# A change to a kernel

A Trainium2 kernel in raw Bass. Each change is traced through the code before it is run; then its result is given, and at the end why.

## The inputs

From the reference program:

~~~python
kernel_name = 'mk_hybrid_d1_jaxref_r8_f1d7cb'
~~~

The reference program's inputs, by name, type and shape:

~~~text
L0_attn_a_hidden_states: float32 [1, 2048, 256]
L0_attn_a_Wq: float32 [256, 384]
L0_attn_a_Wk: float32 [256, 384]
L0_attn_a_Wv: float32 [256, 384]
L0_attn_a_Wa: float32 [256, 6]
L0_attn_a_Wb: float32 [256, 6]
L0_attn_a_Wg: float32 [256, 384]
L0_attn_a_Wo: float32 [384, 256]
L0_attn_a_conv_q: float32 [384, 4]
L0_attn_a_conv_k: float32 [384, 4]
L0_attn_a_conv_v: float32 [384, 4]
L0_attn_a_rms_w: float32 [64]
L0_attn_b_Wq: float32 [256, 256]
L0_attn_b_Wkv: float32 [256, 64]
L0_attn_b_Wk: float32 [64, 256]
L0_attn_b_Wv: float32 [64, 256]
L0_attn_b_Wo: float32 [256, 256]
L0_ffn_gate_up_proj: float32 [8, 352, 256]
L0_ffn_down_proj: float32 [8, 256, 176]
L0_ffn_router_w: float32 [8, 256]
~~~

## The kernel

This version passes the check below. Parts that the changes do not touch are left out, as marked.

~~~python
from contextlib import ExitStack
import numpy as np
import concourse.bass as bass
from concourse import mybir
P = 128
F32 = mybir.dt.float32
F32R = mybir.dt.float32r
BF16 = mybir.dt.bfloat16
I32 = mybir.dt.int32
U32 = mybir.dt.uint32
ALU = mybir.AluOpType
ACT = mybir.ActivationFunctionType
AX = mybir.AxisListType
T, D = 2048, 256
KD = D // P
CH = 512
NCH = T // CH
TPC = CH // P
PAD = 4
EPS = 1e-5
HA, HV, TAPS = 6, 64, 4
UNITS = 2
VT, GT = 4, 3
NE, FH = 8, 176
FK = FH // 2
SLOT_TILES = 23
HB, HD = 16, 16
LAT = 64
PERSIST = 16
WIN = PERSIST + 2 * P
HG = HB // 2
STK = 3 * HD
# ... lines 33 to 35 left out
def now(it, k=1, n=1):
    return (it + 1) * n + k
def before(it, k=1, n=1):
    return it * n + k
def build(nc, t, out):
    ctx = ExitStack()
    with ctx:
        def sb(name, shape, dt=F32):
            return ctx.enter_context(nc.sbuf_tensor(name, shape, dt))
        def sem(name):
            return ctx.enter_context(nc.semaphore(name))
# ... lines 47 to 51 left out
        xTh = sb("xTh", [P, KD, PAD + T], F32R)
        xTl = sb("xTl", [P, KD, PAD + T], F32R)
        xn = sb("xn", [P, T // P, D])
# ... lines 55 to 65 left out
        def xcols(it, t0=0, n=TPC):
# ... lines 67 to 126 left out
        rec_ctx, prep = ExitStack(), ExitStack()
# ... lines 128 to 186 left out
        with ExitStack() as at_ctx:
            at = AttentionConstants(nc, at_ctx, t, sem)
# ... lines 189 to 193 left out
def recurrence_weights(nc, ctx, prep, t, sem):
    def sb(name, shape, dt=F32):
        return ctx.enter_context(nc.sbuf_tensor(name, shape, dt))
# ... lines 197 to 207 left out
    def pb(name, shape, dt=F32):
        return prep.enter_context(nc.sbuf_tensor(name, shape, dt))
# ... lines 210 to 232 left out
        for dst, src in loads:
# ... lines 234 to 272 left out
def recurrence(nc, octx, ctx, wts, x, xn, xTh, xTl, yT, psY, bank, tl, credit, tail_stats_dve, tail_xn_dve, tail_split_dve,
               tail_pool, tail_pe, tail_act, osem, ident, minus_half, m):
    wfh, wfl, wvh, wvl, wgh, wgl, woh, wol, wabh, wabl, sel, selr, headsum, convv, rmsw, sscale = wts
    with ctx:
        def sb(name, shape, dt=F32):
            return ctx.enter_context(nc.sbuf_tensor(name, shape, dt))
        sem = osem
# ... lines 280 to 332 left out
        with nc.Block() as block:
# ... lines 334 to 524 left out
            def _(dve):
# ... lines 526 to 543 left out
                def taps(it, j):
                    for i in range(VT):
                        src = vraw[:, i, PAD - TAPS + 1 + j:PAD - TAPS + 1 + j + CH]
# ... lines 547 to 651 left out
class Routed:
    def __init__(self, nc, octx, t, sem):
        def sb(name, shape, dt=F32):
            return octx.enter_context(nc.sbuf_tensor("f_" + name, shape, dt))
        TH = T // P // 2
        self.gu, self.wr = sb("wgu", [P, KD, NE * 2 * FH]), sb("wr", [P, KD, 2, NE], F32R)
        self.wd_in_dram = t["wd"]
# ... lines 659 to 668 stand in the diff
        self.prod = sb("prod", [P, 2, NE, TH])
        self.lv = sb("lv", [P, 2, TH])
# ... lines 671 to 683 left out
        self.small_in, self.w_in = sem("f_small_in"), sem("f_w_in")
        self.prep, self.filled = sem("f_prep"), sem("f_filled")
        self.lg_ready, self.pre_ready = sem("f_lg"), sem("f_pre")
        self.route, self.ex_done = sem("f_route"), sem("f_ex")
        self.sent = [sem("f_sent0"), sem("f_sent1")]
        self.y_out = [sem(f"f_y_out{i}") for i in range(YB)]
        self.got = [sem(f"f_got{i}") for i in range(GB)]
        self.mix_done, self.x_new = sem("f_mix"), sem("f_xnew")
# ... lines 692 to 699 stand in the diff
            sp.dma_start(self.gu[:, k], t["wgu"][k * P:(k + 1) * P]).then_inc(self.w_in, 16)
# ... lines 701 to 721 stand in the diff
NG = 2 * SLOT_TILES
TAKEN, RANKED, COPIED, EXPERTS_KNOWN, SLOTS_KNOWN, DIFF_KNOWN, SHARED = 2, 10, 12, 19, 29, 32, 35
# ... lines 724 to 727 left out
def unit_no(turn, c):
    return turn * NU + c
# ... lines 730 to 745 left out
class Routing:
# ... lines 747 to 818 left out
    def shares(self):
        dve, m, h = self.dve, self.m, self.h
        mine = slice(h * NTH, (h + 1) * NTH)
# ... lines 822 to 870 left out
def pe_unit_transposed(pe, m, xn, ident, psZ, c, users=1):
    pe.wait_ge(m.xn_done, c + 1)
    if c >= users:
        pe.wait_ge(m.xl_done, c - users + 1)
    for k in range(KD):
        mm = pe.transpose(psZ[:, k * P:(k + 1) * P], xn[:, c, k * P:(k + 1) * P], ident[:])
    mm.then_inc(m.xT_done, 1)
def act_unit_high(act, m, xTh, psZ, c):
    act.wait_ge(m.xT_done, c + 1)
    act.activation(xTh[:, :, c * P:(c + 1) * P], psZ[:, 0:D].rearrange("p (k c) -> p k c", k=KD), ACT.Copy).then_inc(m.xh_done, 1)
def dve_unit_low(dve, m, xTh, xTl, psZ, c):
    dve.wait_ge(m.xh_done, c + 1)
    dve.tensor_tensor(xTl[:, :, c * P:(c + 1) * P], psZ[:, 0:D].rearrange("p (k c) -> p k c", k=KD),
                      xTh[:, :, c * P:(c + 1) * P].bitcast(F32), ALU.subtract).then_inc(m.xl_done, 1)
def experts(nc, m, back, x, xn, xTh, xTl, stats, meanvar, vareps, rstd, minus_half, bank, osem, sems, ident, last,
            at=None, out=None, stored=None):
# ... lines 887 to 892 left out
    def sem(name):
        if name not in sems:
            sems[name] = osem("f_" + name)
        return sems[name]
# ... lines 897 to 903 stand in the diff
        hid = sb("hid", [P, 2, FH])
        hT = sb("hT", [FK, 2, 2 * P])
# ... lines 906 to 911 stand in the diff
        x_in = [sem(f"x_in{i}") for i in range(XB)]
# ... lines 913 to 927 left out
        with nc.Block() as block:
            @block.sync
            def _(sp):
                def load(j):
                    g = tiles(j)
                    sp.wait_ge(m.sent[j // NT], 256 * (turn + 1))
# ... lines 934 to 936 left out
                def store(j):
                    g = tiles(j)
                    sp.wait_ge(y_done, g + 1)
# ... lines 940 to 950 stand in the diff
                        at.load_last(sp)
                    if 0 <= s - 2 < G:
# ... lines 953 to 958 stand in the diff
                        sp.dma_start(out[c * P:(c + 1) * P], xblk(c)).then_inc(stored, 16)
                if last:
                    sp.wait_ge(stored, 16 * NU)
# ... lines 962 to 978 left out
            def _(pe):
# ... lines 980 to 1026 left out
                for s in range(STEPS):
                    if s < G:
                        gate_up(s)
                    if s == RANKS_AT:
                        pe_ranks(pe, m, turn, 1, psZ[:, P:2 * P])
# ... lines 1032 to 1035 left out
                    if 0 <= s - 2 < G:
                        down(s - 2)
# ... lines 1038 to 1044 stand in the diff
                    g = tiles(j)
                    act.wait_ge(tx_done, g + 1)
                    if g >= 2:
                        act.wait_ge(gu_done, g - 1)
                    act.activation(xt[:, g % 2], psX[:, 0:D], ACT.Copy).then_inc(xt_done, 1)
                def silu(j):
# ... lines 1051 to 1054 left out
                    act.activation(act_g[:, g % 2], psG[:, g % 2, 0:FH], ACT.Silu).then_inc(silu_done, 1)
                def y_copy(j):
# ... lines 1057 to 1060 left out
                    act.activation(yout[:, g % YB], psY[:, g % 2, 0:D], ACT.Copy).then_inc(y_done, 1)
                act_ratio(act, m, turn, 0)
                x_out(0)
                for s in range(STEPS):
# ... lines 1065 to 1071 left out
                        act_ratio(act, m, turn, 1)
                    if at is not None and s in WEIGHT_STEPS:
# ... lines 1074 to 1079 stand in the diff
                    g = tiles(j)
                    dve.wait_ge(silu_done, g + 1)
                    if g >= 2:
                        dve.wait_ge(th_done, g - 1)
                    dve.tensor_tensor(hid[:, g % 2], act_g[:, g % 2], psG[:, g % 2, FH:2 * FH], ALU.mult).then_inc(hid_done, 1)
                def hidden_out(j):
# ... lines 1086 to 1089 left out
                    dve.tensor_copy(hT[:, g % 2], psH[0:FK, g % 2, 0:2 * P]).then_inc(hT_done, 1)
# ... lines 1091 to 1102 left out
                for s in range(STEPS):
# ... lines 1104 to 1110 left out
                            dve_unit_stats(dve, m, stats, meanvar, xblk, AT[s])
                    if 0 <= s - 1 < G:
# ... lines 1113 to 1118 stand in the diff
                        second.compare_equal()
                        second.compare()
                    if s == 2:
                        second.choose()
                    if s == RANKS_AT + 1:
                        second.take_counts(psZ[:, P:2 * P])
# ... lines 1125 to 1182 left out
class AttentionConstants:
    names = ("bkv", "bq", "bk", "bv", "bo")
    def __init__(self, nc, ctx, t, osem):
        def sb(name, shape, dt=F32):
            return ctx.enter_context(nc.sbuf_tensor("b_" + name, shape, dt))
        def sem(name):
            return osem("b_" + name)
        shapes = {"bkv": [P, KD, LAT], "bq": [P, KD, D], "bk": [LAT, D], "bv": [LAT, D], "bo": [P, KD, D]}
        self.src = t
        self.wh = {n: sb(n + "h", shapes[n], F32R) for n in self.names}
        self.wl = {n: sb(n + "l", shapes[n], F32R) for n in self.names}
# ... lines 1194 to 1196 left out
        self.eye8 = sb("eye8", [P, HB // 2, PERSIST], BF16)
        self.later = sb("later", [P, P], I32)
        self.QS, self.KS = sb("QS", [P, HB // 2, 6 * P], F32R), sb("KS", [P, HB // 2, 6 * P], F32R)
# ... lines 1200 to 1205 stand in the diff
                    "bk": flat[0:LAT, 640:896], "bv": flat[0:LAT, 896:1152],
                    "bo": flat[:, 128:640].rearrange("p (k c) -> p k c", k=KD)}
    def load(self, sp):
        for n in self.names[:-1]:
            src = self.src[n].rearrange("(k p) m -> p k m", p=P) if n in ("bq", "bkv") else self.src[n]
            sp.dma_start(self.raw[n], src).then_inc(self.w_in[n], 16)
        sp.dma_start(self.maskf[:], self.src["bmask"]).then_inc(self.mask_in, 16)
        sp.dma_start(self.later[:], self.src["blater"]).then_inc(self.mask_in, 16)
    def load_last(self, sp):
        sp.wait_ge(self.wl_done, 2)
        sp.dma_start(self.raw["bo"], self.src["bo"].rearrange("(k p) m -> p k m", p=P)).then_inc(self.w_in["bo"], 16)
    def weight_high(self, act, i):
        n = self.names[i]
        act.wait_ge(self.w_in[n], 16)
        act.activation(self.wh[n][:], self.raw[n], ACT.Copy).then_inc(self.wh_done, 1)
    def weight_low(self, dve, i):
# ... lines 1222 to 1227 stand in the diff
        dve.tensor_copy(self.eye[:], ident[:]).then_inc(self.masks_done, 1)
        dve.tensor_copy(self.eye8[:], ident[:, 0:PERSIST].unsqueeze(1).broadcast_to([P, HB // 2, PERSIST])).then_inc(self.masks_done, 1)
    def pads(self, pool):
        for rows in (slice(32, 64), slice(96, 128)):
            pool.memset(self.KS[rows].bitcast(F32), 1.0).then_inc(self.k_pads, 1)
        for rows in (slice(32, 64), slice(96, 128)):
            pool.memset(self.QS[rows].bitcast(F32), 0.0).then_inc(self.q_pads, 1)
        pool.wait_ge(self.k_pads, 2)
        pool.wait_ge(self.q_pads, 2)
def attention(nc, at, routing, back, x, xn, xTh, xTl, stats, meanvar, vareps, rstd, minus_half, bank, sem, ident):
# ... lines 1238 to 1240 left out
    SLOTS = HB // 2
    NQUAD = SLOTS // 2
    HV1 = HD + 1
    CG = 32
    SCALE = HD ** -0.5
    LEAD = 2
    ctx = ExitStack()
    with ctx:
# ... lines 1249 to 1256 stand in the diff
        KPT = sb("KPT", [P, SLOTS, 2 * PERSIST])
# ... lines 1258 to 1267 left out
        on = sb("on", [P, D])
# ... lines 1269 to 1274 left out
        own_t = psT[:].rearrange("p h (i w k) -> p h i w k", i=2, w=2)
# ... lines 1276 to 1286 stand in the diff
        t_ready, e_done, kept = sem("b_t"), sem("b_e"), sem("b_kept")
# ... lines 1288 to 1293 left out
        ve_done, rstd_done = sem("b_ve"), sem("b_rstd")
        xn_done, xT_ready, xh_done, xl_done = sem("b_xn"), sem("b_xT"), sem("b_xh"), sem("b_xl")
# ... lines 1296 to 1307 left out
        RP = 3
# ... lines 1309 to 1315 left out
        for hc in range(1, NHC):
            PROJ[2 * hc - 2, 0] = ("lat", hc)
            PROJ[2 * hc - 2, 2] = ("q", hc)
            PROJ[2 * hc - 1, 0] = ("k", hc)
            PROJ[2 * hc - 1, 2] = ("v", hc)
# ... lines 1321 to 1339 stand in the diff
                        for blk, src in enumerate((qh, ql, qh)):
                            rows = slice(64 * half + HD * blk, 64 * half + HD * blk + HD)
                            sp.dma_start(QS[rows, :, ring2(hc)].bitcast(F32),
# ... lines 1343 to 1353 stand in the diff
                def max_rows(n):
                    sp.wait_ge(nmt_done, n + 1)
                    for half in range(2):
# ... lines 1357 to 1364 stand in the diff
                    c = i % 4 * CG
                    sp.dma_start(VP[i * PERSIST:(i + 1) * PERSIST, i // 4:NQUAD:2, c:c + HV1],
                                 V[0:PERSIST, 0].rearrange("p (g i) d -> p g i d", g=2)[:, :, i]).then_inc(vp_in, 16)
                for n in range(PERIODS):
                    if 0 <= n - 1 < NB:
                        max_rows(n - 1)
                    if n // 2 + 1 < NHC:
                        if n % 2 == 0:
                            stack_q(n // 2 + 1)
                        else:
                            stack_k(n // 2 + 1)
            @block.gpsimd
            def _(pool):
                pool.memset(V[:], 1.0).then_inc(v_ones, 1)
                for c in range(NTH, NTH + GB - 1):
                    pool_gather(pool, routing, back, 0, c)
                pool.memset(KP[:].bitcast(F32), 0.0).then_inc(kp_zero, 1)
                pool.memset(KPT[:], 0.0).then_inc(kp_zero, 1)
                pool.wait_ge(kp_zero, 2)
                def unit(c):
                    if c + GB - 1 < NU:
# ... lines 1386 to 1392 stand in the diff
                        pool.tensor_copy(KP[r:r + STK, :, half * PERSIST:(half + 1) * PERSIST],
                                         KS[r:r + STK, :, 0:PERSIST]).then_inc(kp_done, 1)
                        pool.tensor_copy(KPT[r:r + STK + 1, :, half * PERSIST:(half + 1) * PERSIST],
                                         KS[r:r + STK + 1, :, 0:PERSIST].bitcast(F32)).then_inc(kp_done, 1)
                    pool.wait_ge(kp_done, 4)
                def rstd_of(b):
                    pool.wait_ge(mv_done, b + 1)
                    if b == 0:
                        pool.wait_ge(routing.xn_done, NU)
# ... lines 1402 to 1404 left out
                    pool.tensor_tensor(rstd[:, 0:1], vareps[:, 0:1], minus_half[:, 0:1], ALU.pow).then_inc(rstd_done, 1)
                def keep(b, u):
                    pool.wait_ge(e_done, quad(b, u + 1))
                    halves_of = prob[:, quad(b, u) % RP].rearrange("p h (i w k) -> p (h i) w k", i=2, w=2)
                    if b > 0:
                        pool.affine_select(halves_of[:, :, 0], halves_of[:, :, 0], [[0, 4], [-1, P]], ALU.is_gt, 0.0,
# ... lines 1411 to 1418 stand in the diff
                        if (n, u) == (1, 0):
                            persistent_keys()
                        if u == 3 and 0 <= n - 4 < NB:
                            rstd_of(n - 4)
                        if 0 <= b < NB and u >= 1:
                            keep(b, u - 1)
                        for i, c in SEND.get((n, u), ()):
                            pool_scatter(pool, routing, xn, 1, 0, i, c)
                        if (n, u) in UNIT:
                            unit(UNIT[n, u])
            @block.tensor
            def _(pe):
# ... lines 1431 to 1438 left out
                def task(what, hc):
                    if what == "lat":
                        if hc == 0:
                            pe.wait_ge(wl_done, 1)
                        else:
                            pe.wait_ge(v_done, hc)
                        if hc == NHC // 2:
                            pe.wait_ge(routing.xl_done, NU)
                        project(psJ[0:LAT, 0:2 * P], "bkv", 0, LAT, hc).then_inc(lat_ready, 1)
                    elif what == "q":
                        if hc == 0:
                            pe.wait_ge(wl_done, 2)
                        pe.wait_ge(latl_done, hc + 1)
                        for g in range(KD):
                            mm = project(psJ[:, g * 2 * P:(g + 1) * 2 * P], "bq", g * P, (g + 1) * P, hc)
                        mm.then_inc(q_ready, 1)
                    elif what == "k":
                        if hc == 0:
                            pe.wait_ge(wl_done, 3)
                        pe.wait_ge(ql_done, hc + 1)
                        for g in range(KD):
                            for n, (w, z) in enumerate(((wh, lath), (wl, lath), (wh, latl))):
                                mm = pe.matmul(psJ[:, g * 2 * P:(g + 1) * 2 * P], w["bk"][:, g * P:(g + 1) * P], z[:],
                                               start=n == 0, stop=n == 2)
                        mm.then_inc(k_ready, 1)
                    else:
                        if hc == 0:
                            pe.wait_ge(wl_done, 4)
                        pe.wait_ge(kl_done, hc + 1)
                        for j in range(2):
                            for n, (w, z) in enumerate(((wh, lath), (wl, lath), (wh, latl))):
                                mm = pe.matmul(psJ[:, j * D:(j + 1) * D], z[:, j * P:(j + 1) * P], w["bv"][:],
                                               start=n == 0, stop=n == 2)
                        mm.then_inc(v_ready, 1)
                def scores(n, u):
# ... lines 1474 to 1486 left out
                    for i in range(2):
                        for half in range(2):
                            rows = slice(64 * half, 64 * half + STK)
# ... lines 1490 to 1513 left out
                def transposed(b, u):
# ... lines 1515 to 1522 left out
                    for i in range(2):
                        for w in range(2):
                            if b == 0 and w == 0:
                                continue
                            for half in range(2):
                                rows = slice(64 * half, 64 * half + 64)
# ... lines 1529 to 1590 left out
                def project_out(b):
                    pe.wait_ge(ol_done, b + 1)
                    if b == 0:
                        pe.wait_ge(wl_done, 5)
                    else:
                        pe.wait_ge(xl_done, b)
# ... lines 1597 to 1602 left out
                def tail_transposed(b):
                    pe.wait_ge(xn_done, b + 1)
                    for k in range(KD):
                        mm = pe.transpose(psY[:, D + k * P:D + (k + 1) * P], xn[:, b, k * P:(k + 1) * P], ident[:])
                    mm.then_inc(xT_ready, 1)
# ... lines 1608 to 1618 stand in the diff
                    for u in range(NSTEP):
                        if n < NB:
                            if u < NQUAD:
# ... lines 1622 to 1627 stand in the diff
                            if (n, u) == (ROUTED_AT + 1, 1):
                                pe.wait_ge(routing.route, routed(1, 0, COPIED))
                            if u > 0:
                                transposed(b, u - 1)
                            elif b >= 1:
# ... lines 1633 to 1635 left out
                        if 0 <= b < NB:
                            if u == 0 and ROUTED_AT <= n <= ROUTED_AT + 1:
                                pe.wait_ge(nmt_done, n)
                            if (n, u) == (ROUTED_AT, 0):
                                pe.wait_ge(xl_done, NTH)
# ... lines 1641 to 1664 left out
            def _(act):
                def task(what, hc):
                    if what == "lat":
                        act.wait_ge(lat_ready, hc + 1)
                        if hc > 0:
                            act.wait_ge(v_ready, hc)
                        act.activation(lath[:], psJ[0:LAT, 0:2 * P], ACT.Copy).then_inc(lath_done, 1)
                    elif what == "q":
                        act.wait_ge(q_ready, hc + 1)
                        if hc > 0:
                            act.wait_ge(q_in[(hc - 1) % 2], halves(hc - 1))
                        act.activation(qh[:].rearrange("p k c -> p (k c)"), psJ, ACT.Copy).then_inc(qh_done, 1)
                    elif what == "k":
                        act.wait_ge(k_ready, hc + 1)
                        if hc > 0:
                            act.wait_ge(k_in[(hc - 1) % 2], halves(hc - 1))
                        act.activation(kh[:].rearrange("p k c -> p (k c)"), psJ, ACT.Copy).then_inc(kh_done, 1)
                    else:
                        act.wait_ge(v_ready, hc + 1)
                        if hc == 0:
                            act.wait_ge(v_ones, 1)
                        if hc >= 3:
                            act.wait_ge(pv_done, quad(2 * hc - 4, NQUAD))
                        r = 2 * hc % RING
                        act.activation(V[:, r:r + 2, :, 0:HD],
                                       psJ.rearrange("p (j h d) -> p j h d", j=2, d=HD), ACT.Copy).then_inc(v_done, 1)
                def stack_k(hc, blk):
                    act.wait_ge(kl_done, hc + 1)
                    if hc >= 3:
                        act.wait_ge(t_ready, quad(2 * hc - 4, NQUAD))
                    rows = slice(64 + HD * blk, 64 + HD * blk + HD)
                    act.dma_start(KS[rows, :, ring2(hc)].bitcast(F32),
                                  (kh, kh, kl)[blk][64:128].bitcast(F32)).then_inc(k_in[hc % 2], 16)
                def expo(b, u):
                    act.wait_ge(t_ready, quad(b, u) + 1)
                    if quad(b, u) >= RP:
                        act.wait_ge(pv_done, quad(b, u) - RP + 1)
                    dst = prob[:, quad(b, u) % RP]
                    if b == 0:
                        ins = act.activation(dst.rearrange("p h (i w k) -> p h i w k", i=2, w=2)[:, :, :, 1],
                                             own_t[:, :, :, 1], ACT.Exp, scale=SCALE)
                    else:
                        ins = act.activation(dst, psT[:], ACT.Exp, scale=SCALE)
# ... lines 1708 to 1712 left out
                def values_out(b):
# ... lines 1714 to 1716 left out
                    act.activation(OT[:], psO, ACT.Copy).then_inc(ot_done, 1)
                def max_out(n):
# ... lines 1719 to 1721 left out
                    act.activation(nmT[:, n % 2], psM, ACT.Copy).then_inc(nmt_done, 1)
                def out_high(b):
# ... lines 1724 to 1727 left out
                    act.activation(oTh[:].rearrange("p k c -> p (k c)"), psY[:, 0:D], ACT.Copy).then_inc(oh_done, 1)
                def tail_high(b):
                    act.wait_ge(xT_ready, b + 1)
                    act.activation(xTh[:, :, b * P:(b + 1) * P], psY[:, D:2 * D].rearrange("p (k c) -> p k c", k=KD), ACT.Copy)\
                       .then_inc(xh_done, 1)
# ... lines 1733 to 1744 stand in the diff
                        if 0 <= b < NB:
                            if u > 0:
                                expo(b, u - 1)
                            elif b >= 1:
# ... lines 1749 to 1751 left out
                        if u == 0 and 0 <= n - 1 < NB:
                            max_out(n - 1)
                        if (n, u) in PROJ:
                            task(*PROJ[n, u])
                        if n % 2 == 1 and u in (1, 2) and n // 2 + 1 < NHC:
                            stack_k(n // 2 + 1, u)
                        if u == 4 and 0 <= n - 3 < NB:
                            out_high(n - 3)
                        if u == 4 and 0 <= n - 4 < NB:
                            tail_high(n - 4)
                        if (n, u) in UNIT_TURNED:
                            unit_high((n, u))
            @block.vector
            def _(dve):
                def task(what, hc):
                    if what == "lat":
                        dve.wait_ge(lath_done, hc + 1)
                        dve.tensor_tensor(latl[:], psJ[0:LAT, 0:2 * P], lath[:].bitcast(F32), ALU.subtract).then_inc(latl_done, 1)
                    elif what == "q":
                        dve.wait_ge(qh_done, hc + 1)
                        dve.tensor_tensor(ql[:].rearrange("p k c -> p (k c)"), psJ,
                                          qh[:].rearrange("p k c -> p (k c)").bitcast(F32), ALU.subtract).then_inc(ql_done, 1)
                    elif what == "k":
                        dve.wait_ge(kh_done, hc + 1)
                        dve.tensor_tensor(kl[:].rearrange("p k c -> p (k c)"), psJ,
                                          kh[:].rearrange("p k c -> p (k c)").bitcast(F32), ALU.subtract).then_inc(kl_done, 1)
# ... lines 1778 to 1799 left out
                def normalize(b):
# ... lines 1801 to 1805 left out
                    dve.tensor_tensor(on[:].rearrange("p (h d) -> p h d", d=HD), o_heads[:, :, 0:HD],
                                      rinv[:].unsqueeze(2).broadcast_to([P, HB, HD]), ALU.mult).then_inc(on_done, 1)
                def out_low(b):
# ... lines 1809 to 1811 left out
                    dve.tensor_tensor(oTl[:].rearrange("p k c -> p (k c)"), psY[:, 0:D],
                                      oTh[:].rearrange("p k c -> p (k c)").bitcast(F32), ALU.subtract).then_inc(ol_done, 1)
                def add_and_stats(b):
                    dve.wait_ge(y_ready, b + 1)
                    dve.tensor_tensor(xblk(b), psY[:, D:2 * D], xblk(b), ALU.add).then_inc(x_new, 1)
# ... lines 1817 to 1819 left out
                    if b > 0:
                        dve.wait_ge(rstd_done, b)
                    dve.bn_aggr(meanvar[:, 0, :], stats[:, 0, :]).then_inc(mv_done, 1)
                def tail_norm(b):
                    dve.wait_ge(rstd_done, b + 1)
                    if b > 0:
                        dve.wait_ge(xT_ready, b)
                    dve.tensor_scalar(xn[:, b, :], xblk(b), meanvar[:, 0, 0:1], rstd[:, 0:1], ALU.subtract, ALU.mult)\
                       .then_inc(xn_done, 1)
                def tail_low(b):
# ... lines 1830 to 1837 stand in the diff
                dve.memset(pp[:], 0.0).then_inc(pp_zero, 1)
                first = Routing(dve, routing, 1, 0)
                def unit(step):
                    if step in UNIT_LOW:
                        c = UNIT_LOW[step]
                        dve_unit_low(dve, routing, xTh, xTl, bank[3][:, c % 2], c)
                    if step in UNIT_NORM:
                        dve_unit_norm(dve, routing, xn, meanvar, rstd, xblk, UNIT_NORM[step])
# ... lines 1846 to 1853 stand in the diff
                        if n < NB:
                            if u < NQUAD:
# ... lines 1856 to 1909 left out
~~~

## The check

Each version is built for the chip and then run in the instruction-level simulator with its race detector on. The run must end, and the outputs must be finite and agree with the reference within bounds. A version can fail by a data race, a semaphore race, a deadlock, NaN or inf, wrong values, a read of memory that it has not written, or a refusal by the build. The simulator fills memory that was never written with NaN and refuses most reads of bytes that still belong to an earlier tile.

## Change 1, to the kernel above

~~~diff
--- before.py
+++ after.py
@@ -659,10 +659,11 @@
         self.lower = sb("lower", [P, NE * NE])
         self.tri, self.ones = sb("tri", [P, P], BF16), sb("ones", [P, P], BF16)
         self.tile_index = sb("tile", [1, SLOT_TILES])
-        self.zero = sb("zero", [P, D])
-        self.r_raw, self.t_raw = sb("wr_raw", [P, KD, NE]), sb("tri_raw", [P, P])
+        self.zero = sb("zero", [P, D], F32R)
         self.L = sb("L", [P, TH, NE])
         self.cmp1, self.cmp2 = sb("cmp1", [P, TH, NE * NE]), sb("cmp2", [P, TH, NE * NE])
+        self.t_raw = self.cmp1[:, 0:2].rearrange("p t e -> p (t e)")
+        self.r_raw = self.cmp1[:, 2, 0:KD * NE].rearrange("p (k e) -> p k e", k=KD)
         self.rank = sb("rank", [P, TH, NE])
         self.pick = sb("pick", [P, 2, NE, TH])
         self.both = sb("both", [P, NE, TH], BF16)
@@ -692,8 +693,8 @@
         self.st_done, self.mv_done, self.ve_done, self.rstd_done = sem("f_st"), sem("f_mv"), sem("f_ve"), sem("f_rstd")
         self.xn_done, self.xT_done, self.xh_done, self.xl_done = sem("f_xn"), sem("f_xT"), sem("f_xh"), sem("f_xl")
     def load(self, sp, t):
-        sp.dma_start(self.r_raw[:], t["wr"].rearrange("(k p) m -> p k m", p=P)).then_inc(self.small_in, 16)
-        sp.dma_start(self.t_raw[:], t["tri"]).then_inc(self.small_in, 16)
+        sp.dma_start(self.r_raw, t["wr"].rearrange("(k p) m -> p k m", p=P)).then_inc(self.small_in, 16)
+        sp.dma_start(self.t_raw, t["tri"]).then_inc(self.small_in, 16)
         sp.dma_start(self.lower[:], t["lower"].broadcast_to([P, NE * NE])).then_inc(self.small_in, 16)
         sp.dma_start(self.tile_index[:], t["tile"]).then_inc(self.small_in, 16)
         for k in range(KD):
@@ -701,21 +702,24 @@
         sp.wait_ge(self.prep, 1)
         for h in range(2):
             sp.dma_start(self.xs[h].rearrange("(t p) d -> p t d", p=P),
-                         self.zero[:].unsqueeze(1).broadcast_to([P, SLOT_TILES, D])).then_inc(self.filled, 16)
+                         self.zero[:].bitcast(F32).unsqueeze(1).broadcast_to([P, SLOT_TILES, D])).then_inc(self.filled, 16)
     def clear(self, dve):
-        dve.memset(self.zero[:], 0.0).then_inc(self.prep, 1)
+        dve.memset(self.zero[:].bitcast(F32), 0.0).then_inc(self.prep, 1)
         dve.memset(self.ones[:], 1.0).then_inc(self.prep, 1)
         dve.memset(self.ones8[:], 1.0).then_inc(self.prep, 1)
     def prepare(self, dve):
         dve.wait_ge(self.small_in, 64)
-        dve.tensor_copy(self.wr[:, :, 0], self.r_raw[:]).then_inc(self.prep, 1)
-        dve.tensor_copy(self.tri[:], self.t_raw[:])
+        dve.tensor_copy(self.wr[:, :, 0], self.r_raw).then_inc(self.prep, 1)
+        dve.tensor_copy(self.tri[:], self.t_raw)
         dve.wait_ge(self.prep, 4)
-        dve.tensor_tensor(self.wr[:, :, 1], self.r_raw[:], self.wr[:, :, 0].bitcast(F32), ALU.subtract)
+        dve.tensor_tensor(self.wr[:, :, 1], self.r_raw, self.wr[:, :, 0].bitcast(F32), ALU.subtract)
 HOIST = (True, True)
 SPREAD_COMBINE = True
 RANKS_AT, SHARES_AT = 3, 8
 WEIGHT_STEPS = (9, 10, 11, 12, 15)
+PAIR_STEPS = {SLOT_TILES + 10: "lat", SLOT_TILES + 12: "q", SLOT_TILES + 14: "k"}
+STACK_STEPS = {SLOT_TILES + 14 + i: ("q", i) for i in range(3)}
+STACK_STEPS.update({SLOT_TILES + 17 + i: ("k", i) for i in range(3)})
 YB, GB = 3, 3
 NTH = T // P // 2
 NU = 2 * NTH
@@ -897,7 +901,7 @@
     with ctx:
         def sb(name, shape, dt=F32):
             return ctx.enter_context(nc.sbuf_tensor(f"f{turn + 1}_{name}", shape, dt))
-        wd = sb("wd", [FK, 2, NE * 2 * FH])
+        wd = sb("wd", [FK, 2, (NE - 1) * 2 * FH + D])
         xin = sb("xin", [P, XB, D])
         xt = sb("xt", [P, 2, D])
         act_g = sb("act_g", [P, 2, FH])
@@ -906,6 +910,7 @@
         yout = sb("yout", [P, YB, D])
         if at is not None:
             at.raw_in(sb("raw", [P, 1152]))
+            at.first_pair_in(xn, m.zero)
         psG, psH, psY = bank[0], bank[1], bank[2]
         psX, psZ = bank[3][:, 0], bank[3][:, 1]
         d_in = sem("d_in")
@@ -940,11 +945,11 @@
                     sp.dma_start(m.ys[j // NT][j % NT * P:(j % NT + 1) * P], yout[:, g % YB]).then_inc(m.y_out[g % YB], 16)
                 if not HOIST[turn]:
                     for k in range(2):
-                        sp.dma_start(wd[:, k], m.wd_in_dram[k * FK:(k + 1) * FK]).then_inc(d_in, 16)
+                        sp.dma_start(wd[:, k], m.wd_in_dram[k * FK:(k + 1) * FK, 0:(NE - 1) * 2 * FH + D]).then_inc(d_in, 16)
                 for s in range(-3, STEPS):
                     if s == -1 and HOIST[turn]:
                         for k in range(2):
-                            sp.dma_start(wd[:, k], m.wd_in_dram[k * FK:(k + 1) * FK]).then_inc(d_in, 16)
+                            sp.dma_start(wd[:, k], m.wd_in_dram[k * FK:(k + 1) * FK, 0:(NE - 1) * 2 * FH + D]).then_inc(d_in, 16)
                     if s == 4 and at is not None:
                         at.load(sp)
                     if s == WEIGHT_STEPS[3] and at is not None:
@@ -953,6 +958,8 @@
                         store(s - 2)
                     if 0 <= s + 3 < G:
                         load(s + 3)
+                    if at is not None and s in STACK_STEPS:
+                        at.pair_stack(sp, *STACK_STEPS[s])
                     if last and s - 1 in AT:
                         c = AT[s - 1]
                         sp.wait_ge(m.x_new, unit_no(turn, c) + 1)
@@ -1038,7 +1045,11 @@
                     if not last and s - 1 in AT:
                         if AT[s - 1] == 0:
                             pe.wait_ge(m.route, routed(turn, 1, COPIED))
+                        if at is not None and s - 1 in PAIR_STEPS:
+                            at.pair_low_known(pe, PAIR_STEPS[s - 1])
                         pe_unit_transposed(pe, m, xn, ident, psZ, AT[s - 1])
+                    if at is not None and s in PAIR_STEPS:
+                        at.pair_pe(pe, PAIR_STEPS[s], m, xTh, xTl, psZ)
             @block.scalar
             def _(act):
                 def x_out(j):
@@ -1074,6 +1085,8 @@
                         at.weight_high(act, WEIGHT_STEPS.index(s))
                     if not last and s - 1 in AT:
                         act_unit_high(act, m, xTh, psZ, AT[s - 1])
+                    if at is not None and s in PAIR_STEPS:
+                        at.pair_high(act, PAIR_STEPS[s], m, psZ)
             @block.vector
             def _(dve):
                 def hidden(j):
@@ -1113,6 +1126,8 @@
                         hidden_out(s - 1)
                     if not last and s in AT:
                         dve_unit_norm(dve, m, xn, meanvar, rstd, xblk, AT[s])
+                    if at is not None and s - 1 in PAIR_STEPS:
+                        at.pair_low(dve, PAIR_STEPS[s - 1], m, psZ)
                     if not last and s - 1 in AT:
                         dve_unit_low(dve, m, xTh, xTl, psZ, AT[s - 1])
                     if s == 1:
@@ -1200,6 +1215,11 @@
         self.w_in = {n: sem("in_" + n) for n in self.names}
         self.mask_in, self.wh_done, self.wl_done = sem("mask_in"), sem("wh"), sem("wl")
         self.q_pads, self.k_pads, self.masks_done = sem("q_pads"), sem("k_pads"), sem("masks")
+        self.latl = sb("latl", [LAT, 2 * P], F32R)
+        self.lat_ready, self.lath_done, self.latl_done = sem("lat"), sem("lath"), sem("latl")
+        self.q_ready, self.qh_done, self.ql_done = sem("q"), sem("qh"), sem("ql")
+        self.k_ready, self.kh_done, self.kl_done = sem("k"), sem("kh"), sem("kl")
+        self.q_in, self.k_in = [sem("q_in0"), sem("q_in1")], [sem("k_in0"), sem("k_in1")]
     def raw_in(self, flat):
         self.raw = {"bkv": flat[:, 0:128].rearrange("p (k c) -> p k c", k=KD),
                     "bq": flat[:, 128:640].rearrange("p (k c) -> p k c", k=KD),
@@ -1222,6 +1242,74 @@
         n = self.names[i]
         dve.wait_ge(self.wh_done, i + 1)
         dve.tensor_tensor(self.wl[n][:], self.raw[n], self.wh[n][:].bitcast(F32), ALU.subtract).then_inc(self.wl_done, 1)
+    def first_pair_in(self, xn, zero):
+        self.lath = zero[0:LAT]
+        rows = [xn[:, c:c + KD].bitcast(F32R) for c in range(NTH, 2 * NTH, KD)]
+        self.qh0, self.ql0, self.kh0, self.kl0 = rows
+    def pair_pe(self, pe, what, m, xTh, xTl, dst):
+        wh, wl = self.wh, self.wl
+        if what == "lat":
+            pe.wait_ge(m.xl_done, 2)
+            pe.wait_ge(self.wl_done, 1)
+            for n, (k, w, z) in enumerate((k, w, z) for k in range(KD) for w, z in ((wh, xTh), (wl, xTh), (wh, xTl))):
+                mm = pe.matmul(dst[0:LAT, 0:2 * P], w["bkv"][:, k], z[:, k, 0:2 * P], start=n == 0, stop=n == 3 * KD - 1)
+            mm.then_inc(self.lat_ready, 1)
+        elif what == "q":
+            pe.wait_ge(m.xl_done, 3)
+            pe.wait_ge(self.wl_done, 2)
+            for g in range(KD):
+                for n, (k, w, z) in enumerate((k, w, z) for k in range(KD) for w, z in ((wh, xTh), (wl, xTh), (wh, xTl))):
+                    mm = pe.matmul(dst[:, g * 2 * P:(g + 1) * 2 * P], w["bq"][:, k, g * P:(g + 1) * P], z[:, k, 0:2 * P],
+                                   start=n == 0, stop=n == 3 * KD - 1)
+            mm.then_inc(self.q_ready, 1)
+        else:
+            pe.wait_ge(m.xl_done, 4)
+            pe.wait_ge(self.latl_done, 1)
+            pe.wait_ge(self.wl_done, 3)
+            for g in range(KD):
+                for n, (w, z) in enumerate(((wh, self.lath), (wl, self.lath), (wh, self.latl[:]))):
+                    mm = pe.matmul(dst[:, g * 2 * P:(g + 1) * 2 * P], w["bk"][:, g * P:(g + 1) * P], z, start=n == 0, stop=n == 2)
+            mm.then_inc(self.k_ready, 1)
+    def pair_low_known(self, pe, what):
+        pe.wait_ge({"lat": self.latl_done, "q": self.ql_done, "k": self.kl_done}[what], 1)
+    def pair_high(self, act, what, m, src):
+        if what == "lat":
+            act.wait_ge(self.lat_ready, 1)
+            act.activation(self.lath, src[0:LAT, 0:2 * P], ACT.Copy).then_inc(self.lath_done, 1)
+        elif what == "q":
+            act.wait_ge(m.sent[1], 256)
+            act.wait_ge(self.q_ready, 1)
+            act.activation(self.qh0, src.rearrange("p (k c) -> p k c", k=KD), ACT.Copy).then_inc(self.qh_done, 1)
+        else:
+            act.wait_ge(self.k_ready, 1)
+            act.activation(self.kh0, src.rearrange("p (k c) -> p k c", k=KD), ACT.Copy).then_inc(self.kh_done, 1)
+    def pair_low(self, dve, what, m, src):
+        if what == "lat":
+            dve.wait_ge(self.lath_done, 1)
+            dve.tensor_tensor(self.latl[:], src[0:LAT, 0:2 * P], self.lath.bitcast(F32), ALU.subtract).then_inc(self.latl_done, 1)
+        elif what == "q":
+            dve.wait_ge(m.sent[1], 256)
+            dve.wait_ge(self.qh_done, 1)
+            dve.tensor_tensor(self.ql0, src.rearrange("p (k c) -> p k c", k=KD), self.qh0.bitcast(F32), ALU.subtract)\
+               .then_inc(self.ql_done, 1)
+        else:
+            dve.wait_ge(self.kh_done, 1)
+            dve.tensor_tensor(self.kl0, src.rearrange("p (k c) -> p k c", k=KD), self.kh0.bitcast(F32), ALU.subtract)\
+               .then_inc(self.kl_done, 1)
+    def pair_stack(self, sp, what, blk):
+        for half in range(2):
+            rows = slice(64 * half + HD * blk, 64 * half + HD * blk + HD)
+            mine = slice(64 * half, 64 * half + 64)
+            if what == "q":
+                sp.wait_ge(self.ql_done, 1)
+                sp.wait_ge(self.q_pads, 2)
+                sp.dma_start(self.QS[rows, :, 0:2 * P].bitcast(F32),
+                             (self.qh0, self.ql0, self.qh0)[blk][mine].bitcast(F32)).then_inc(self.q_in[0], 16)
+            else:
+                sp.wait_ge(self.kl_done, 1)
+                sp.wait_ge(self.k_pads, 2)
+                sp.dma_start(self.KS[rows, :, 0:2 * P].bitcast(F32),
+                             (self.kh0, self.kh0, self.kl0)[blk][mine].bitcast(F32)).then_inc(self.k_in[0], 16)
     def constants(self, dve, ident):
         dve.wait_ge(self.mask_in, 32)
         dve.tensor_copy(self.maskT[:], self.maskf[:]).then_inc(self.masks_done, 1)
@@ -1249,8 +1337,8 @@
         def sb(name, shape, dt=F32):
             return ctx.enter_context(nc.sbuf_tensor("b_" + name, shape, dt))
         wh, wl, maskT, eye, eye8, later, QS, KS = at.wh, at.wl, at.maskT, at.eye, at.eye8, at.later, at.QS, at.KS
-        wl_done, masks_done, q_pads, k_pads = at.wl_done, at.masks_done, at.q_pads, at.k_pads
-        lath, latl = sb("lath", [LAT, 2 * P], F32R), sb("latl", [LAT, 2 * P], F32R)
+        wl_done, masks_done = at.wl_done, at.masks_done
+        lath, latl = at.lath, at.latl
         qh, ql = sb("qh", [P, KD, 2 * P], F32R), sb("ql", [P, KD, 2 * P], F32R)
         kh, kl = sb("kh", [P, KD, 2 * P], F32R), sb("kl", [P, KD, 2 * P], F32R)
         KP = sb("KP", [P, SLOTS, 2 * PERSIST], F32R)
@@ -1276,11 +1364,11 @@
         o_heads = psX.rearrange("p (h s) -> p h s", s=CG)
         v_ones, kp_zero, vp_zero = sem("b_v_ones"), sem("b_kp_zero"), sem("b_vp_zero")
         kp_done, vp_in = sem("b_kp"), sem("b_vp_in")
-        lat_ready, lath_done, latl_done = sem("b_lat"), sem("b_lath"), sem("b_latl")
-        q_ready, qh_done, ql_done = sem("b_q"), sem("b_qh"), sem("b_ql")
-        k_ready, kh_done, kl_done = sem("b_k"), sem("b_kh"), sem("b_kl")
+        lat_ready, lath_done, latl_done = at.lat_ready, at.lath_done, at.latl_done
+        q_ready, qh_done, ql_done = at.q_ready, at.qh_done, at.ql_done
+        k_ready, kh_done, kl_done = at.k_ready, at.kh_done, at.kl_done
         v_ready, v_done = sem("b_v"), sem("b_vdone")
-        q_in, k_in = [sem("b_q_in0"), sem("b_q_in1")], [sem("b_k_in0"), sem("b_k_in1")]
+        q_in, k_in = at.q_in, at.k_in
         s_ready, sel_done, m_done = sem("b_s"), sem("b_sel"), sem("b_m")
         sp_ready, sp_done, nm_done = sem("b_sp"), sem("b_spdone"), sem("b_nm")
         mt_ready, nmt_done, nm_in = sem("b_mt"), sem("b_nmt"), [sem("b_nm_in0"), sem("b_nm_in1")]
@@ -1321,19 +1409,16 @@
         LOW_PART = {(n, u + (what == "q")): (what, hc) for (n, u), (what, hc) in PROJ.items()}
         def step_of(s):
             return s // NSTEP, s % NSTEP
-        AHEAD = 4
-        UNIT = {step_of(i - AHEAD): NTH + i for i in range(NTH)}
-        UNIT_NORM = {step_of(i - AHEAD + 1): NTH + i for i in range(NTH)}
-        UNIT_TURNED = {step_of(i - AHEAD + 2): NTH + i for i in range(NTH)}
-        UNIT_LOW = {step_of(i - AHEAD + 3): NTH + i for i in range(NTH)}
-        LEAD_IN = [step_of(i) for i in range(-AHEAD, 0)]
+        UNIT_STEPS = (1, 3, 5, 7, 9, 11, 13, 14)
+        UNIT = {step_of(s): NTH + i for i, s in enumerate(UNIT_STEPS)}
+        UNIT_NORM = {step_of(s + 1): NTH + i for i, s in enumerate(UNIT_STEPS)}
+        UNIT_TURNED = {step_of(s + 2): NTH + i for i, s in enumerate(UNIT_STEPS)}
+        UNIT_LOW = {step_of(s + 3): NTH + i for i, s in enumerate(UNIT_STEPS)}
         with nc.Block() as block:
             @block.sync
             def _(sp):
                 def stack_q(hc):
                     sp.wait_ge(ql_done, hc + 1)
-                    if hc == 0:
-                        sp.wait_ge(q_pads, 2)
                     if hc >= 3:
                         sp.wait_ge(t_ready, quad(2 * hc - 5, NQUAD))
                     for half in range(2):
@@ -1343,11 +1428,9 @@
                                          src[64 * half:64 * half + 64].bitcast(F32)).then_inc(q_in[hc % 2], 16)
                 def stack_k(hc):
                     sp.wait_ge(kl_done, hc + 1)
-                    if hc == 0:
-                        sp.wait_ge(k_pads, 2)
                     if hc >= 3:
                         sp.wait_ge(t_ready, quad(2 * hc - 4, NQUAD))
-                    for half, blk in ((0, 0), (0, 1), (0, 2), (1, 0), (1, 1), (1, 2))[:6 if hc == 0 else 4]:
+                    for half, blk in ((0, 0), (0, 1), (0, 2), (1, 0), (1, 1), (1, 2))[:4]:
                         rows = slice(64 * half + HD * blk, 64 * half + HD * blk + HD)
                         sp.dma_start(KS[rows, :, ring2(hc)].bitcast(F32),
                                      (kh, kh, kl)[blk][64 * half:64 * half + 64].bitcast(F32)).then_inc(k_in[hc % 2], 16)
@@ -1357,8 +1440,6 @@
                         row = 64 * half + 3 * HD
                         sp.dma_start(QS[row:row + 1, :, ring(n)].bitcast(F32),
                                      nmT[half * SLOTS:(half + 1) * SLOTS, n % 2].bitcast(F32)).then_inc(nm_in[n % 2], 16)
-                stack_q(0)
-                stack_k(0)
                 sp.wait_ge(v_done, 1)
                 sp.wait_ge(vp_zero, 1)
                 for i in range(HB // 2):
@@ -1386,7 +1467,6 @@
                         pool_gather(pool, routing, back, 0, c + GB - 1)
                     pool_deviation(pool, routing, vareps, meanvar, rstd, minus_half, c)
                 def persistent_keys():
-                    pool.wait_ge(routing.rstd_done, NU)
                     pool.wait_ge(k_in[0], 96)
                     for half in range(2):
                         r = 64 * half
@@ -1411,8 +1491,6 @@
                                            base=0, channel_multiplier=1)
                     pool.affine_select(halves_of[:, :, 1], halves_of[:, :, 1], [[0, 4], [1, P]], ALU.is_ge, 0.0,
                                        base=0, channel_multiplier=-1).then_inc(kept, 1)
-                for step in LEAD_IN:
-                    unit(UNIT[step])
                 for n in range(PERIODS):
                     b = n - LEAD
                     for u in range(NSTEP):
@@ -1608,11 +1686,6 @@
                 def unit_turned(step):
                     c = UNIT_TURNED[step]
                     pe_unit_transposed(pe, routing, xn, ident, bank[3][:, c % 2], c, users=2)
-                for what in ("lat", "q", "k", "v"):
-                    task(what, 0)
-                for step in LEAD_IN:
-                    if step in UNIT_TURNED:
-                        unit_turned(step)
                 pe.wait_ge(masks_done, 3)
                 for n in range(PERIODS):
                     b = n - LEAD
@@ -1622,6 +1695,8 @@
                                 scores(n, u)
                             elif n >= 1:
                                 scores_persist(n)
+                        if (n, u) == (0, 0):
+                            task("v", 0)
                         if 0 <= b < NB:
                             if (n, u) == (ROUTED_AT, 1):
                                 pe.wait_ge(routing.route, routed(1, 0, TAKEN))
@@ -1733,12 +1808,7 @@
                 def unit_high(step):
                     c = UNIT_TURNED[step]
                     act_unit_high(act, routing, xTh, bank[3][:, c % 2], c)
-                for what in ("lat", "q", "k", "v"):
-                    task(what, 0)
-                for step in LEAD_IN:
-                    if step in UNIT_TURNED:
-                        unit_high(step)
-                act.wait_ge(wl_done, 5)
+                task("v", 0)
                 for n in range(PERIODS):
                     b = n - LEAD
                     for u in range(NSTEP):
@@ -1830,8 +1900,6 @@
                     dve.wait_ge(xh_done, b + 1)
                     dve.tensor_tensor(xTl[:, :, b * P:(b + 1) * P], psY[:, D:2 * D].rearrange("p (k c) -> p k c", k=KD),
                                       xTh[:, :, b * P:(b + 1) * P].bitcast(F32), ALU.subtract).then_inc(xl_done, 1)
-                for what in ("lat", "q", "k"):
-                    task(what, 0)
                 for r in range(YB):
                     dve.wait_ge(routing.y_out[r], 16 * uses(tile_no(0, NG), r, YB))
                 dve.memset(VP[:], 0.0).then_inc(vp_zero, 1)
@@ -1846,8 +1914,8 @@
                     if step in UNIT:
                         dve_mix(dve, routing, back, xblk, 0, UNIT[step])
                         dve_unit_stats(dve, routing, stats, meanvar, xblk, UNIT[step])
-                for step in LEAD_IN:
-                    unit(step)
+                dve.wait_ge(q_in[0], 96)
+                dve.wait_ge(k_in[0], 96)
                 for n in range(PERIODS):
                     b = n - LEAD
                     for u in range(NSTEP):
~~~

### Trace

1. Hunks in order.
- Routed: `zero` becomes F32R; `t_raw` and `r_raw` become views of `cmp1`; load, fill, clear and prepare follow.
- Constants: `PAIR_STEPS` is 33 lat, 35 q, 37 k; `STACK_STEPS` is 37 to 39 q, 40 to 42 k.
- `wd` narrows from 2816 to 2720 columns, with both loads.
- experts: `first_pair_in`, and pair calls on SP, PE, ACT and DVE, through `psZ`.
- AttentionConstants: `latl` and the lat/q/k semaphores move here, with the pair methods.
- attention: lead-in removed, task 0 of lat/q/k removed, v(0) moved, unit steps now 1, 3, 5, 7, 9, 11, 13, 14; new DVE waits on `q_in[0]` and `k_in[0]`.

2. Views of `cmp1`. TH is 16 // 2 = 8, so `cmp1` is [128, 8, 64]. `[:, 0:2]` gives 128 columns for `tri`; `[:, 2, 0:16]` gives KD × NE = 16. They are disjoint. The loads still bring `small_in` to 64, and `prepare` waits for it. Could a later compare overwrite them early? Comparison is DVE work needing logits, while `prepare` reads them on that DVE queue beforehand; the logits need `wr`, whose low part is the last such read. The hand-over after that read is in left-out lines. Nothing printed breaks it.

3. `wd` width. 7 × 352 + 256 = 2720. The last expert starts at 2464 and its D = 256 columns end at 2720. The DRAM slice has the same width, and the unused tail of the last block is dropped. The exact `down` slice is left out, but D output columns match `psY[:, g % 2, 0:D]`.

4. Space. Added per partition: `latl`, 1024 bytes. Removed: 512 + 64 in Routed and 2 × 96 × 4 = 768 in experts, 1344 in all. In attention two 1024-byte tiles go and one has come. Neither phase grows.

5. `zero` as `lath`. The memset and fill go through F32 bitcasts. Does the fill DMA still read `zero` when ACT writes `lath`? ACT waits `lat_ready`, which follows `xl_done` 2, expert outputs already mixed. Those experts consumed scattered rows of `xs`, and scatters must land after the fill; the scatter's own wait on `filled` is left out. The chain is many steps long, and no later printed line reads `zero` as zeros.

6. `psZ` against the unit transposes. PE calls `pair_low_known` inside `s - 1 in AT`, so it protects only if 33, 35 and 37 lie in AT; AT is left out. The waits `xl_done` 2, 3, 4 for lat, q, k fit units at every second step: unit 1 at 31, 2 at 33, 3 at 35, 4 at 37. Under that layout, PE at 32 transposes unit 1, DVE at 32 makes `xl_done` 2, and PE at 33 writes lat. ACT at 33 copies; DVE at 34 subtracts after `lath_done`. PE at 34 waits `latl_done` before unit 2 overwrites the bank. At 35, q waits `xl_done` 3, and PE at 36 waits `ql_done`; k repeats this at 37 and 38. Every turn of the bank has a wait each way. `psX` is the other half of `bank[3]`.

7. Can these waits lock? DVE at 34 runs `pair_low` before `dve_unit_low`; it needs ACT at 33 and PE at 33 only. PE at 34 needs `latl_done` from DVE at 34, placed after `hidden_out(33)` and before the unit's low part. PE's hidden and down work comes earlier in its step. All dependencies go forward. No cycle appears here.

8. Operands. `xTh[:, k, 0:256]` is units 0 and 1, indexed without PAD as `act_unit_high` writes. Lat is 64 × 256, q and k are 128 × 512 over `psZ`, one 2 KiB bank. The second `start` group clears bits, not data, of the finished first group, as the Trainium skill's PSUM page states. DVE takes one PSUM input and one SBUF input. Weights: bkv, bq, bk lows finish at steps 10 to 12, and `wl_done` is waited for.

9. `xn[:, 8:16]` as q and k rows. Four views of [128, 2, 256] fill tiles 8 to 15. The old readers are half 1's scatters: 8 tiles × 2 × 16 = 256, and both ACT and DVE wait `m.sent[1]` 256 before q. K follows on the same engines. The first-half units write only xn 0 to 7. New overwriting starts with `UNIT_NORM` in attention, and DVE first waits `q_in[0]` and `k_in[0]` for 96 = 3 × 2 × 16. That closes the write after the DMA reads.

10. Stacks. SP at 37 to 39 waits `ql_done` and `q_pads`; at 40 to 42 `kl_done` and `k_pads`. Is `pads` issued before that? The printed attention Pool program does not call it, and its place is left out. Pads need no computed input, but a call after Pool's last unit would stop SP and hence its loads. The printed lines show no such placement. Source [64, 2, 256] and destination [16, 8, 256] hold 32768 elements each, as in `stack_q`.

11. Semaphore counts. Attention takes the same objects, with lat, q and k already at 1. `task(what, hc)` waits `hc + 1`, so hc = 1 continues at 2. `k_in[0]` stands at 96 as the old six DMAs gave. The hc = 2 increments follow DVE's later subtractions, after its wait, so they cannot stand in for the first 96.

12. v(0). PE issues it at (0, 0) after scores; ACT waits for it first. It reads `lath`, `latl` and bv, waiting `wl_done` 4 and `kl_done` 1. SP's VP copies wait `v_done`, and DVE zeroes VP without depending on SP's later work. Dropping ACT's `wl_done` 5 leaves `project_out(0)`, which waits 5 itself.

13. Unit steps. With u reaching 4 and NQUAD = 4, take NSTEP = 5. First: mix at 1, norm 2, turned 3, low 4. Middle: 9, 10, 11, 12. Last: 14, 15, 16, 17, which is (3, 2). `persistent_keys` runs at step 5, where a wait for `rstd_done` NU would stop Pool before its own later units; its removal is needed, and KP copies depend only on `k_in`. `rstd_of(0)` at (4, 3) waits `xn_done` NU, met after step 15. Lat for hc = 4 is at (6, 0), step 30, after 17.

14. Pool at step 11 does `keep(0, 0)`, then `unit`. It needs ACT's expo at step 11 and DVE statistics at step 11; DVE norm at 12, PE at 13 and ACT at 13 follow. At 14 the pattern holds. Gather of c + 2 needs an earlier mix. No cycle.

15. `bank[3]` now stays in use through step 17, formerly 6. Do attention outputs use it earlier? The assignments of psO, psX and psY are left out. `out_high(0)` comes at (3, 4), step 19, so psY's use there lies past 17, while value products begin during n = 2. The compressed final step 14 makes the low part finish just before that tail; a conflict is possible but not shown.

16. Weighing. No printed line yields a fault. Open points are the `bank[3]` map and the pads' place, both unseen. The riskiest new access is the reuse of xn 8 to 15, closed by `act.wait_ge(m.sent[1], 256)` and by DVE's waits for 96. The forecast is a pass.

Verdict before the run: it passes the check (chance of passing: 75 in 100).

### Result

The version failed with a data race.

~~~text
RaceCondition: Serialization hazard (Pool instruction with Q7 core 4 reading SBUF partitions 64-79 then Pool instruction with Q7 core 0 reading SBUF partitions 64-79): the earlier instruction completes at semaphore $132 >= 128 and engine Pool has only waited for $132 >= 96 when the current instruction issues; two Q7 cores both reading, or both writing, the same 16 SBUF partitions at the same time can corrupt data and hang the Pool engine (seen on trn2 hardware). Make the Pool engine wait for the earlier instruction's completion before it issues the current one.
Earlier instruction:
I-5549 :  PL DMACopy out=[dt.float32@back_set+1280:[[1536, 128], [1, 256]]] in=[dt.float32@ys1_set:[[256, 2944], [1, 256]], dt.uint32@f_slots_set+27:[[32, 128], [1, 1]], R[Pool_last_index_5547]] queue=qPoolDynamic mode=Copy oob_is_err=True cce_op=AluOpType.bypass single_packet=False ant_dge_precooked=False  update:S[f_got2]+=16
Current instruction:
I-5558 :  PL TensorCopy out=[dt.float32r@b_KP_set+16400:[[256, 48], [32, 8], [1, 16]]] in=[dt.float32r@b_KS_set+393216:[[6144, 48], [768, 8], [1, 16]]]  update:S[b_kp]++1
~~~

## Trying a fix

The message pairs a Pool gather with the second copy group of `persistent_keys`. Column 27 is 16 + 11, so the gather is unit 11's second. Units 2, 5, 8 and 11 use `got[2]`, two gathers of 16 each, hence 128; the 96 stops at unit 8. `unit(9)` issues it at step 3. At step 5 the KS copy starts at partition 64, where core 0 reads what core 4 serves for the gather. The deleted `pool.wait_ge(routing.rstd_done, NU)` had supplied completion. Step 13 rightly found that NU would now lock, but replaced it with nothing. Gather 10 on `got[1]` is open too, and likely unit 9's last deviation instruction. Pool needs all three `got` at 128 and `rstd_done` at NTH + 2, just before these copies, where no later unit is needed.

~~~diff
--- before.py
+++ after.py
@@ -1468,4 +1468,7 @@
                     pool_deviation(pool, routing, vareps, meanvar, rstd, minus_half, c)
                 def persistent_keys():
+                    pool.wait_ge(routing.rstd_done, NTH + 2)
+                    for r in range(GB):
+                        pool.wait_ge(routing.got[r], 32 * ((NTH + 4) // GB))
                     pool.wait_ge(k_in[0], 96)
                     for half in range(2):
~~~

Before step 5 Pool has issued gathers through unit 11 and deviations through unit 9. Twelve units over three buffers give four uses each, so every wait is 128, and `rstd_done` is 10. Gather 12 comes after the copies, so no increment is left uncounted before the waits. All awaited work is already issued, so no cycle arises, and no space is added. The remaining risk is a fault hidden behind this one, chiefly in the unseen `bank[3]` map or another Pool instruction. Chance of passing: 77 in 100.

The patched version passed the check.

The run confirms that the waits before the copies remove the race and bring no deadlock; it was not on a chip. It cures the fault and keeps the pair work and the unit spacing. It gives up the overlap of gathers 10 and 11 with the `KP` and `KPT` copies. No run tested the `rstd_done` wait or those on `got[0]` and `got[1]` alone. The `rstd_done` wait rests on left-out deviation lines, as "likely" says. The wait on `got[0]` likely adds nothing: unit 9's statistics already follow its mix.

## Why change 1 failed

The rule is the message's: two Pool instructions in which different Q7 cores both read, or both write, the same 16 partitions need a completion wait between them. Cores are counted from the operand's start, so a copy that starts at partition 64 is misaligned with a gather that starts at 0.

Before the change the gathers, mixes and deviations of all units were issued by step 3, and the NU wait followed every deviation, hence every mix and gather. The message reports corruption and possible hangs on trn2, so a chip is exposed too.

The trace in hindsight. Step 13 went wrong in the second half of "its removal is needed, and KP copies depend only on `k_in`". It checked data dependence and did not ask what else that wait ordered. Step 14 noted that the gather of c + 2 needs an earlier mix, yet no step compared the gathers ahead with the copies.

The printed code showed much of it, though not the gather's partitions, which stand in left-out lines and are known from the message: `r = 64 * half` gives a Pool operand starting at 64, `unit(c)` issues `c + GB - 1`, and with NSTEP = 5, as step 13 took it, only units 8 and 9 come before (1, 0), while unit 11's mix comes only at step 7. `pool.wait_ge(k_in[0], 96)` is for other DMAs.

Step 16 was wrong that "No printed line yields a fault", and it named the wrong riskiest place, the `xn` reuse. Its two open points, the `bank[3]` map and the pads, were not the failure; the patched version leaves both alone and passes.

To carry over. When a Pool wait is removed or units are spread past a Pool instruction, list the Pool instructions still in flight there, gathers included. Where their operands start at different partitions, compare each Q7 core's partitions, reads with reads and writes with writes, not just the data dependences.
